# A change to a kernel

A Trainium2 kernel in raw Bass. Each change is traced through the code before it is run; then its result is given, and at the end why.

## The inputs

From the reference program:

~~~python
kernel_name = 'mk_macaron_d1_jaxref_r8_3f3598'
~~~

The reference program's inputs, by name, type and shape:

~~~text
L0_attn_x: float32 [2, 1024, 128]
L0_attn_q_w1: float32 [128, 128]
L0_attn_q_b1: float32 [128]
L0_attn_q_w2: float32 [128, 128]
L0_attn_q_b2: float32 [128]
L0_attn_k_w1: float32 [128, 128]
L0_attn_k_b1: float32 [128]
L0_attn_k_w2: float32 [128, 128]
L0_attn_k_b2: float32 [128]
L0_attn_v_w: float32 [128, 128]
L0_attn_v_b: float32 [128]
L0_attn_g_w: float32 [128, 128]
L0_attn_g_b: float32 [128]
L0_attn_p_w: float32 [128, 128]
L0_attn_p_b: float32 [128]
L0_ffn_cn_w1: float32 [128, 128]
L0_ffn_cn_b1: float32 [128]
L0_ffn_cn_w2: float32 [128, 64]
L0_ffn_cn_b2: float32 [64]
L0_ffn_cn_w3: float32 [64, 32]
L0_ffn_cn_b3: float32 [32]
L0_ffn_cn_w4: float32 [32, 1]
L0_ffn_cn_b4: float32 [1]
L0_ffn_gc_w1: float32 [128, 64]
L0_ffn_gc_b1: float32 [64]
L0_ffn_gc_w2: float32 [64, 32]
L0_ffn_gc_b2: float32 [32]
L0_ffn_gc_w3: float32 [32, 1]
L0_ffn_gc_b3: float32 [1]
L0_ffn_adaptive_range: float32 [1]
~~~

## The kernel

This version passes the check below. Parts that the changes do not touch are left out, as marked.

~~~python
import concourse.bass as bass
import concourse.mybir as mybir
from concourse.alu_op_type import AluOpType as ALU
from contextlib import ExitStack
B, N, D, H = 2, 1024, 128, 16
HD = D // H
SLOTS = B * N // D
T = N // SLOTS
GROUPS, GS = 4, SLOTS // 4
GW = GS * D
CYCLES = 3
ITEMS = CYCLES * GROUPS
SCALE = HD ** -0.5
EPS = 1e-5
EXP_TOP = 2.0 ** 60
BASE_COUPLING = 0.1
EARLY = dict(ident=(0, 128), w1=(128, 256), w1t=(256, 384), vec=(384, 400), sel=(400, 402))
# ... lines 18 to 23 stand in the diff
    return max(end for _, end in table.values())
def build(nc, x, early, net, att, rows, out):
    f32, bf16 = mybir.dt.float32, mybir.dt.bfloat16
    ACT = mybir.ActivationFunctionType
    scratch = nc.dram_tensor("x_mid_scratch", (B * N, D), f32).ap()
    with ExitStack() as ctx:
        def sb(name, shape, dt=f32):
            return ctx.enter_context(nc.sbuf_tensor(name, shape, dt))
        def sem(name):
            return ctx.enter_context(nc.semaphore(name))
        early_sb = sb("early_sb", [128, width(EARLY)])
# ... lines 35 to 41 left out
        def A(name):
            return att_sb[:, ATT[name][0]:ATT[name][1]]
        def vec(name, parts=128):
            at = EARLY["vec"][0] + VEC[name]
            return early_sb[0:parts, at:at + 1]
        ident = E("ident")
        derived = sb("derived", [128, 4])
        half_b4, half_gb3, range_07, range_03 = (derived[:, i:i + 1] for i in range(4))
        minus_half = sb("minus_half", [128, GS])
        ones_bf = sb("ones_bf", [128, 128], bf16)
# ... lines 52 to 59 left out
        x_mid = sb("x_mid", [128, SLOTS, D])
        x_att = sb("x_att", [128, SLOTS, D])
        x_out = sb("x_out", [128, SLOTS, D])
        ln = sb("ln", [128, SLOTS, D])
        tln = sb("tln", [128, SLOTS, D])
        lnT = sb("lnT", [128, SLOTS * D])
        pq = sb("pq", [128, SLOTS, 2, D])
        pre = sb("pre", [128, SLOTS, D])
        rot = sb("rot", [128, SLOTS, D])
        token_sum = sb("token_sum", [128, 2, GROUPS, B])
        stats = sb("stats", [128, 3 * GROUPS, GS, 6])
        moments = sb("moments", [128, 3 * GROUPS, GS, 2])
        small = sb("small", [128, 3 * GROUPS, 4, GS])
        h1 = sb("h1", [128, 2, GW])
# ... lines 74 to 80 stand in the diff
        h1q = sb("h1q", [128, B, SLOTS, T])
        h1k = sb("h1k", [128, B, SLOTS, T])
        vT = sb("vT", [128, B, SLOTS, T])
        gate = sb("gate", [128, SLOTS, D])
        qk = sb("qk", [128, 8, GS, D])
        am = sb("am", [128, B, D])
        ai = sb("ai", [128, B, D])
        zr = sb("zr", [128, B, D])
        zi = sb("zi", [128, B, D])
        mix = sb("mix", [128, B, D])
        og = sb("og", [128, H, SLOTS, HD])
        ogT = sb("ogT", [128, H, D])
        bank = [ctx.enter_context(nc.psum_tensor(f"bank{i}", [128, 512], f32)) for i in range(8)]
# ... lines 94 to 105 stand in the diff
            sem(n) for n in ("trans_done", "trans_read", "pq_done", "pq_read"))
        coupling_ready, rot_ready, finish_coef_ready, twisted_ready = (
            sem(n) for n in ("coupling_ready", "rot_ready", "finish_coef_ready", "twisted_ready"))
        pre_ready, l2_done, gelu2_done, l3_done, gelu3_done, l4_done, tanh_done = (
            sem(n) for n in ("pre_ready", "l2_done", "gelu2_done", "l3_done", "gelu3_done", "l4_done", "tanh_done"))
        gf_pe, gf_act, x_mid_ready, x_out_ready = (sem(n) for n in ("gf_pe", "gf_act", "x_mid_ready", "x_out_ready"))
        proj1_done, proj1_read, qk_done, exp_done, clamp_done, log_done, soft_done = (
            sem(n) for n in ("proj1_done", "proj1_read", "qk_done", "exp_done", "clamp_done", "log_done",
                             "soft_done"))
        a_done, am_ready, zsum_done, mix_ready, mixed_done, og_ready, proj_done, x_att_ready = (
            sem(n) for n in ("a_done", "am_ready", "zsum_done", "mix_ready", "mixed_done", "og_ready",
                             "proj_done", "x_att_ready"))
        def use_ln(f, g):
            return 24 * f + (0, 1, 3, 5)[g]
        def use_pre(f, s):
            return 24 * f + ((2, 4, 6, 7)[s] if s < GROUPS else GROUPS + s)
        def use_ln_att(g):
            return 16 + g
        def use_og(hg):
            return 20 + hg
        LN_SRC = [x_in, x_mid, x_att]
        def group(t, g):
            return t[:, GS * g:GS * g + GS]
        block = ctx.enter_context(nc.Block())
        @block.sync
        def _(sp):
# ... lines 132 to 137 left out
            for g in range(GROUPS):
                sp.wait_ge(x_mid_ready, g + 1)
                sp.dma_start(s_v[:, GS * g:GS * g + GS, :], group(x_mid, g)).then_inc(x_mid_stored, 16)
# ... lines 141 to 145 left out
            for g in range(GROUPS):
                sp.wait_ge(x_out_ready, g + 1)
                for b in range(B):
                    dst = out[N * b + GS * T * g:N * b + GS * T * (g + 1), :].rearrange("(h t) f -> t h f", t=T)
                    sp.dma_start(dst, x_out[T * b:T * b + T, GS * g:GS * g + GS, :]).then_inc(out_stored, 16)
            sp.wait_ge(out_stored, 16 * GROUPS * B)
        @block.gpsimd
        def _(pool):
            steps = [0]
            def then(ins):
# ... lines 156 to 211 stand in the diff
            then(nc.gpsimd.tensor_tensor(row_rest[:, :], row_rest[:, :], row_mid[:, :], ALU.subtract))
            then(nc.gpsimd.tensor_scalar(row_pick[:, :], row_hi[:, :], ident[0:3, 0:1], 0.0, ALU.mult, ALU.add))
            then(nc.gpsimd.tensor_scalar(row_part[:, :], row_mid[:, :], ident[0:3, 1:2], 0.0, ALU.mult, ALU.add))
            then(nc.gpsimd.tensor_tensor(row_pick[:, :], row_pick[:, :], row_part[:, :], ALU.add))
            then(nc.gpsimd.tensor_scalar(row_part[:, :], row_rest[:, :], ident[0:3, 2:3], 0.0, ALU.mult, ALU.add))
            nc.gpsimd.tensor_tensor(bias_rows[0:3, :], row_pick[:, :], row_part[:, :],
                                    ALU.add).then_inc(bias_rows_ready, 1)
# ... lines 219 to 233 stand in the diff
        def _(act):
            act.dma_start(early_sb[:, :], early).then_inc(early_loaded, 16)
            act.dma_start(net_sb[:, :], net).then_inc(net_loaded, 16)
            nc.scalar.preload_act_table_set("gelu_and_others")
            def take_transposed(use, dst, func=ACT.Identity, bias=0.0):
                act.wait_ge(trans_done, use + 1)
                nc.scalar.activation(dst, trans_ps[use % 2][:, :], func, bias=bias).then_inc(trans_read, 1)
            def gelu1(f, s):
                n = ITEMS * f + s
                if n >= 2:
                    act.wait_ge(l2_done, n - 1)
                take_transposed(use_pre(f, s), h1[:, n % 2], ACT.Gelu, vec("b1"))
            def gelu2(f, s):
                n = ITEMS * f + s
                act.wait_ge(l2_done, n + 1)
                if n >= 2:
                    act.wait_ge(l3_done, n - 1)
                nc.scalar.activation(h2[:, n % 2], l2_ps[:, 0:GW // 2], ACT.Gelu,
                                     bias=vec("b2")).then_inc(gelu2_done, 1)
            def gelu3(f, s):
                n = ITEMS * f + s
                act.wait_ge(l3_done, n + 1)
                if n >= 2:
                    act.wait_ge(l4_done, n - 1)
                nc.scalar.activation(h3[:, n % 2], l3_ps[:, 0:GW // 4], ACT.Gelu,
                                     bias=vec("b3")).then_inc(gelu3_done, 1)
            def tanh(f, s):
                n = ITEMS * f + s
                act.wait_ge(l4_done, n + 1)
                nc.scalar.activation(tf[:, n], l4_ps[:, 0:GS], ACT.Tanh, bias=half_b4, scale=0.5
                                     ).then_inc(tanh_done, 1)
            def take_ln(f, g):
                act.wait_ge(trans_done, use_ln(f, g) + 1)
                for b in range(B):
                    src = trans_ps[use_ln(f, g) % 2][:, :].rearrange("p (s b t) -> p b s t", s=GS, b=B)[:, b]
# ... lines 269 to 280 stand in the diff
                nc.scalar.activation(dst[:, :, 0:4:3], src[:, :, 2:0:-1], ACT.Identity)
                nc.scalar.activation(dst[:, :, 1:3], src[:, :, 3::-3], ACT.Identity,
                                     scale=-1.0).then_inc(tln_ready, 1)
            def context_step(f, k):
                act.wait_ge(gf_pe, 3 * f + k + 1)
                if k == 0:
                    ins = nc.scalar.activation(gf[0:64, f, 2:4], gf_ps[0:64, 8:10], ACT.Gelu, bias=vec("gc1", 64),
                                               scale=1.0 / N)
                elif k == 1:
                    wide = gf_ps[0:32, 16:18].unsqueeze(2).to_broadcast([32, B, T])
                    ins = nc.scalar.activation(g2x[:, f, :].rearrange("p (b t) -> p b t", b=B), wide, ACT.Gelu,
                                               bias=vec("gc2", 32))
                else:
# ... lines 294 to 340 stand in the diff
                    nc.scalar.activation(e, e, ACT.Ln, bias=1.0).then_inc(log_done, 1)
            nc.scalar.preload_act_table_set("gelu_and_others")
            for hg in range(GROUPS):
                take_transposed(use_og(hg), group(ogT, hg).rearrange("p h e -> p (h e)"))
            ffn(1)
        @block.vector
        def _(dve):
            steps = [0]
            def then(ins):
                steps[0] += 1
                ins.then_inc(dve_step, 1)
                dve.wait_ge(dve_step, steps[0])
            def bn_stats(n):
                layer, g = divmod(n, GROUPS)
                if layer == 0:
                    dve.wait_ge(x_loaded[g], 16)
                else:
                    dve.wait_ge((x_mid_ready, x_att_ready)[layer - 1], g + 1)
                for j in range(GS):
                    last = nc.vector.bn_stats(stats[:, n, j], LN_SRC[layer][:, GS * g + j])
                last.then_inc(stats_ready, 1)
                dve.wait_ge(stats_ready, n + 1)
                for j in range(GS):
                    last = nc.vector.bn_aggr(moments[:, n, j], stats[:, n, j])
                last.then_inc(moments_ready, 1)
            def normalise(g):
                dve.wait_ge(rstd_ready, g + 1)
                for j in range(GS):
                    last = nc.vector.tensor_scalar(ln[:, GS * g + j], x_in[:, GS * g + j],
# ... lines 370 to 387 stand in the diff
                    at = GS * g + j
                    if cycle == 1:
# ... lines 390 to 437 stand in the diff
            def mix_second(b):
                dve.wait_ge(zsum_done, b + 1)
                nc.vector.tensor_scalar(zr[:, b], bank[6 + b][:, D:2 * D], float(D), None, ALU.add)
                dve.wait_ge(am_ready, b + 1)
                then(nc.vector.tensor_tensor(ai[:, b], am[:, b], ident, ALU.add))
                then(nc.vector.reciprocal(zi[:, b], zr[:, b]))
                nc.vector.tensor_tensor(mix[:, b], ai[:, b], zi[:, b], ALU.mult).then_inc(mix_ready, 1)
            dve.wait_ge(att_loaded, 16)
            for n in range(8 + 3):
# ... lines 447 to 453 stand in the diff
                    nc.vector.tensor_scalar(e, e, EXP_TOP, None, ALU.min).then_inc(clamp_done, 1)
                if n == 8:
                    mix_first(0)
                if n == 9:
# ... lines 458 to 460 left out
            for g in range(GROUPS):
                dve.wait_ge(mixed_done, g + 1)
                nc.vector.tensor_tensor(og[:, :, GS * g:GS * g + GS, :].rearrange("p h j n -> p j h n"),
                                        bank[2 + g][:, :].rearrange("p (j h n) -> p j h n", j=GS, h=H),
                                        group(gate, g).rearrange("p j (h n) -> p j h n", h=H),
                                        ALU.mult).then_inc(og_ready, 1)
            dve.wait_ge(x_att_loaded, 16 * B)
            for hg in range(GROUPS):
                dve.wait_ge(proj_done, hg + 1)
# ... lines 470 to 484 stand in the diff
                pe.wait_ge(ln_ready, GROUPS * layer + g + 1)
                transpose_group(use, [ln[:, GS * g + j] for j in range(GS)])
            def products_pq(f, g):
                pe.wait_ge(trans_read, use_ln(f, g) + 1)
                for half in range(2):
                    if f or g:
                        pe.wait_ge(pq_read, 2 * (GROUPS * f + g) + half - 1)
                    for j in range(2):
                        at = D * (GS * g + 2 * half + j)
                        last = nc.tensor.matmul(pq_ps[half][:, 2 * D * j:2 * D * (j + 1)], lnT[:, at:at + D],
                                                early_sb[:, EARLY["w1"][0]:EARLY["w1t"][1]],
                                                start=True, stop=True)
                    last.then_inc(pq_done, 1)
            def transpose_pre(f, s):
                cycle, g = divmod(s, GROUPS)
# ... lines 500 to 509 stand in the diff
                if n:
                    pe.wait_ge(gelu2_done, n)
                if n == ITEMS:
                    pe.wait_ge(x_att_ready, 3)
                for half in range(2):
                    last = nc.tensor.matmul(l2_ps[64 * half:64 * half + 64, 0:GW // 2], W("w2"),
                                            h1[:, n % 2, GW // 2 * half:GW // 2 * (half + 1)],
                                            start=True, stop=True)
                last.then_inc(l2_done, 1)
            def layer3(f, s):
                n = ITEMS * f + s
                pe.wait_ge(gelu2_done, n + 1)
                if n:
                    pe.wait_ge(gelu3_done, n)
                if n == ITEMS:
                    pe.wait_ge(x_att_ready, 4)
                for half in range(2):
                    last = nc.tensor.matmul(l3_ps[64 * half:64 * half + 64, 0:D], W("w3"),
                                            h2[:, n % 2, D * half:D * half + D], start=True, stop=True)
                last.then_inc(l3_done, 1)
            def layer4(f, s):
                n = ITEMS * f + s
                pe.wait_ge(gelu3_done, n + 1)
                if n:
                    pe.wait_ge(tanh_done, n)
                nc.tensor.matmul(l4_ps[:, 0:GS], h3[:, n % 2], W("w4"), start=True, stop=True).then_inc(l4_done, 1)
            def context_step(f, k):
                if k == 0:
                    pe.wait_ge(trans_read, use_ln(f, GROUPS - 1) + 1)
                    for g in range(GROUPS):
                        ins = nc.tensor.matmul(gf_ps[0:64, 8:10], W("gc1"), token_sum[:, f, g],
                                               start=(g == 0), stop=(g == GROUPS - 1))
                else:
                    pe.wait_ge(gf_act, 3 * f + k)
                    if k == 1:
                        ins = nc.tensor.matmul(gf_ps[0:32, 16:18], W("gc2", 64), gf[0:64, f, 2:4],
                                               start=True, stop=True)
                    else:
                        ins = nc.tensor.matmul(gf_ps[:, 24:25], g2x[:, f], W("gc3", 32), start=True, stop=True)
# ... lines 549 to 573 stand in the diff
                                 start=True, stop=False, skip_group_check=True)
                for j, tile in enumerate(tiles):
# ... lines 576 to 597 stand in the diff
                       A("g")).then_inc(proj1_done, 1)
            def softplus_inputs(i):
# ... lines 600 to 612 stand in the diff
                if i == 0:
                    pe.wait_ge(tanh_done, ITEMS)
                for j in range(GS):
                    last = nc.tensor.matmul(bank[6 + b][:, 0:D], qk[:, 2 * i + 1, j], qk[:, 2 * i, j],
                                            start=(u == 0 and j == 0), stop=(u == 1 and j == GS - 1))
                if u == 1:
                    last.then_inc(a_done, 1)
            def z_sum(b):
                pe.wait_ge(am_ready, b + 1)
                nc.tensor.matmul(bank[6 + b][:, D:2 * D], A("ones"), am[:, b], start=True,
# ... lines 623 to 638 stand in the diff
                        last = nc.tensor.matmul(bank[2 + g][T * b:T * b + T, D * j:D * j + D],
                                                vT[:, b, GS * g + j, :], mix[:, b], start=True, stop=True)
                last.then_inc(mixed_done, 1)
            pe.wait_ge(og_ready, GROUPS)
# ... lines 643 to 645 left out
            for hg in range(GROUPS):
                if hg + 1 < GROUPS:
                    transpose_og(hg + 1)
                pe.wait_ge(trans_read, use_og(hg) + 1)
                biased(bank[2 + hg], "p", [ogT[:, GS * hg + j] for j in range(GS)], A("p")).then_inc(proj_done, 1)
            pe.wait_ge(x_att_ready, 2)
# ... lines 652 to 661 left out
    def put(dst, table, name, value, row=0, col=0):
# ... lines 663 to 674 left out
    for name, (value, times) in columns.items():
# ... lines 676 to 688 left out
    rows = np.tile(np.concatenate([a["attn_g_b"], a["attn_q_b2"], a["attn_k_b2"], a["attn_p_b"]])[None], (3, 1))
# ... lines 690 to 698 left out
~~~

## The check

Each version is built for the chip and then run in the instruction-level simulator with its race detector on. The run must end, and the outputs must be finite and agree with the reference within bounds. A version can fail by a data race, a semaphore race, a deadlock, NaN or inf, wrong values, a read of memory that it has not written, or a refusal by the build. The simulator fills memory that was never written with NaN and refuses most reads of bytes that still belong to an earlier tile. The race detector takes semaphore waits and drains, with what follows from them, as order. Queue order serves between TensorE's matmuls and transposes, except in the row-tile case below; on another engine it does not order a compute instruction's write after an earlier compute instruction's read, whatever the distance. It also counts as data races, when nothing orders them, two engines on one PSUM bank and 32-partition quadrant, reads included; two matmuls from different row tiles of one tiling mode into one bank and quadrant; and two Pool instructions in which different Q7 cores both read or both write the same 16 partitions, the cores being counted from each operand's start partition. A wait on an engine's compute instruction covers its earlier compute instructions. Most reads of SBUF or PSUM bytes last written under another tensor's name are refused, padding included.

## Change 1, to the kernel above

~~~diff
--- before.py
+++ after.py
@@ -18,6 +18,7 @@
 NET = dict(w2=(0, 64), w3=(64, 128), w4=(128, 132), gc1=(132, 196), gc2=(196, 228), gc3=(228, 229))
 ATT = dict(q1=(0, 128), k1=(128, 256), v=(256, 384), g=(384, 512), q2=(512, 640), k2=(640, 768),
            p=(768, 896), mask=(896, 1024), ones=(1024, 1152))
+C1, C2, PROD, SUM, AB2, TURN2, BASE, DIR, PART, AB3 = 0, 1, 2, 3, 4, 6, 8, 10, 12, 14
 VEC = dict(b1=0, b2=1, b3=2, q1=3, k1=4, v=5, b4=6, gc1=7, gc2=8, gc3=9, range=10)
 ROWS = dict(g=0, q2=1, k2=2, p=3)
 def width(table):
@@ -74,7 +75,7 @@
         h2 = sb("h2", [128, 2, GW // 2])
         h3 = sb("h3", [128, 2, GW // 4])
         tf = sb("tf", [128, 2 * ITEMS, GS])
-        coef = sb("coef", [128, 2 * GROUPS, 16, GS])
+        coef = sb("coef", [128, 2, 16, GROUPS, GS])
         gf = sb("gf", [128, 2, 8])
         g2x = sb("g2x", [32, 2, 128])
         alpha = sb("alpha", [128, 2])
@@ -94,12 +95,14 @@
         trans_ps = bank[0:2]
         pq_ps = bank[2:4]
         l2_ps, l3_ps, l4_ps, gf_ps = bank[4:8]
+        soft_ps = bank[2:6] + bank[0:2]
         x_loaded = [sem(f"x_loaded{g}") for g in range(GROUPS)]
         early_loaded, net_loaded, att_loaded, rows_loaded = (
             sem(n) for n in ("early_loaded", "net_loaded", "att_loaded", "rows_loaded"))
         x_mid_stored, x_att_loaded, out_stored = (sem(n) for n in ("x_mid_stored", "x_att_loaded", "out_stored"))
-        consts_ready, signs_ready, bias_rows_ready, pool_step, dve_step = (
-            sem(n) for n in ("consts_ready", "signs_ready", "bias_rows_ready", "pool_step", "dve_step"))
+        ones_ready, consts_ready, signs_ready, bias_rows_ready, pool_step, dve_step = (
+            sem(n) for n in ("ones_ready", "consts_ready", "signs_ready", "bias_rows_ready", "pool_step", "dve_step"))
+        alpha_ready, terms_ready, straight_ready = (sem(n) for n in ("alpha_ready", "terms_ready", "straight_ready"))
         stats_ready, moments_ready, rstd_ready, ln_ready, tln_ready = (
             sem(n) for n in ("stats_ready", "moments_ready", "rstd_ready", "ln_ready", "tln_ready"))
         trans_done, trans_read, pq_done, pq_read = (
@@ -156,56 +159,53 @@
                 steps[0] += 1
                 ins.then_inc(pool_step, 1)
                 pool.wait_ge(pool_step, steps[0])
-            def rstd(n, apply):
+            def rstd(n):
                 mv, o = moments[:, n], small[:, n]
                 pool.wait_ge(moments_ready, n + 1)
                 nc.gpsimd.tensor_scalar(o[:, 0], mv[:, :, 0], -1.0, 0.0, ALU.mult, ALU.add)
                 then(nc.gpsimd.tensor_scalar(o[:, 1], mv[:, :, 1], 1.0, EPS, ALU.mult, ALU.add))
                 then(nc.gpsimd.tensor_tensor(o[:, 2], o[:, 1], minus_half[:, :], ALU.pow))
-                ins = nc.gpsimd.tensor_tensor(o[:, 3], o[:, 2], o[:, 0], ALU.mult)
-                ins.then_inc(rstd_ready, 1)
-                if apply:
-                    pool.wait_ge(rstd_ready, n + 1)
-                    layer, g = divmod(n, GROUPS)
-                    for j in range(GS):
-                        last = nc.gpsimd.tensor_scalar(ln[:, GS * g + j], LN_SRC[layer][:, GS * g + j],
-                                                       o[:, 2, j:j + 1], o[:, 3, j:j + 1], ALU.mult, ALU.add)
-                    last.then_inc(ln_ready, 1)
+                nc.gpsimd.tensor_tensor(o[:, 3], o[:, 2], o[:, 0], ALU.mult).then_inc(rstd_ready, 1)
             def rotate(f, g):
-                pool.wait_ge(coupling_ready, ITEMS * f + g + 1)
+                pool.wait_ge(coupling_ready, 2 * GROUPS * f + g + 1)
                 for j in range(GS):
                     at = GS * g + j
-                    last = nc.gpsimd.tensor_scalar(rot[:, at], pq[:, at, 0], coef[:, GROUPS * f + g, 0, j:j + 1],
+                    last = nc.gpsimd.tensor_scalar(rot[:, at], pq[:, at, 0], coef[:, f, C1, g, j:j + 1],
                                                    -1.0, ALU.mult, ALU.mult)
                 then(last)
                 nc.gpsimd.tensor_tensor(group(rot, g), group(rot, g), group(pq, g)[:, :, 1],
                                         ALU.add).then_inc(rot_ready, 1)
+            def finish_terms(f):
+                def rows(first, count=1):
+                    return coef[:, f, first:first + count].rearrange("p r g j -> p r (g j)")
+                pool.wait_ge(coupling_ready, 2 * GROUPS * (f + 1))
+                pool.wait_ge(alpha_ready, f + 1)
+                nc.gpsimd.tensor_tensor(rows(PROD), rows(C1), rows(C2), ALU.mult)
+                then(nc.gpsimd.tensor_tensor(rows(SUM), rows(C1), rows(C2), ALU.add))
+                for row, src, by, plus in ((AB2, PROD, -0.5, 0.5), (AB2 + 1, SUM, 0.5, 0.0),
+                                           (TURN2, SUM, -0.5, 0.0), (TURN2 + 1, PROD, -0.5, 0.5)):
+                    last = nc.gpsimd.tensor_scalar(rows(row), rows(src), by, plus, ALU.mult, ALU.add)
+                then(last)
+                nc.gpsimd.tensor_scalar(rows(DIR, 2), rows(TURN2, 2), range_03, 0.0, ALU.mult, ALU.add)
+                then(nc.gpsimd.tensor_scalar(rows(BASE, 2), rows(TURN2, 2), alpha[:, f:f + 1], 0.0,
+                                             ALU.mult, ALU.add))
+                nc.gpsimd.tensor_tensor(rows(BASE, 2), rows(BASE, 2), rows(AB2, 2),
+                                        ALU.add).then_inc(terms_ready, 1)
             def scale_twisted(f, g):
                 pool.wait_ge(tln_ready, GROUPS * f + g + 1)
                 pool.wait_ge(finish_coef_ready, GROUPS * f + g + 1)
                 for j in range(GS):
                     t = tln[:, GS * g + j]
-                    last = nc.gpsimd.tensor_scalar(t, t, coef[:, GROUPS * f + g, 12, j:j + 1], 0.0,
+                    last = nc.gpsimd.tensor_scalar(t, t, coef[:, f, AB3 + 1, g, j:j + 1], 0.0,
                                                    ALU.mult, ALU.add)
                 last.then_inc(twisted_ready, 1)
             nc.gpsimd.memset(minus_half[:, :], -0.5)
-            nc.gpsimd.memset(ones_bf[:, :], 1.0)
+            nc.gpsimd.memset(ones_bf[:, :], 1.0).then_inc(ones_ready, 1)
             then(nc.gpsimd.memset(bias_rows[:, :], 0.0))
-            rstd(0, apply=False)
+            for g in range(GROUPS):
+                rstd(g)
+            pool.wait_ge(rows_loaded, 16)
             pool.wait_ge(early_loaded, 16)
-            pool.wait_ge(rstd_ready, 1)
-            for p in (0, 96):
-                m = early_sb[p:p + 32, EARLY["w1t"][0]:EARLY["w1t"][1]]
-                ins = nc.gpsimd.tensor_scalar(m, m, -1.0, 0.0, ALU.mult, ALU.add)
-                ins.then_inc(signs_ready, 1)
-            pool.wait_ge(signs_ready, 2)
-            nc.gpsimd.tensor_scalar(half_b4, vec("b4"), 0.5, 0.0, ALU.mult, ALU.add)
-            nc.gpsimd.tensor_scalar(half_gb3, vec("gc3"), 0.5, 0.0, ALU.mult, ALU.add)
-            nc.gpsimd.tensor_scalar(range_07, vec("range"), 0.7, 0.0, ALU.mult, ALU.add)
-            nc.gpsimd.tensor_scalar(range_03, vec("range"), 0.3, 0.0, ALU.mult, ALU.add).then_inc(consts_ready, 1)
-            for g in range(1, GROUPS):
-                rstd(g, apply=False)
-            pool.wait_ge(rows_loaded, 16)
             then(nc.gpsimd.tensor_copy(row_hi[:, :], rows_sb[:, :]))
             then(nc.gpsimd.tensor_tensor(row_rest[:, :], rows_sb[:, :], row_hi[:, :], ALU.subtract))
             then(nc.gpsimd.tensor_copy(row_mid[:, :], row_rest[:, :]))
@@ -219,15 +219,17 @@
             pool.wait_ge(bias_rows_ready, 1)
             for g in range(GROUPS):
                 rotate(0, g)
-            for g in range(GROUPS):
-                scale_twisted(0, g)
-                if g >= 1:
-                    rstd(GROUPS + g - 1, apply=True)
-            rstd(2 * GROUPS - 1, apply=True)
-            for g in range(GROUPS):
-                rstd(2 * GROUPS + g, apply=True)
+            finish_terms(0)
+            scale_twisted(0, 0)
+            for g in range(GROUPS):
+                if g + 1 < GROUPS:
+                    scale_twisted(0, g + 1)
+                rstd(GROUPS + g)
+            for g in range(GROUPS):
+                rstd(2 * GROUPS + g)
             for g in range(GROUPS):
                 rotate(1, g)
+            finish_terms(1)
             for g in range(GROUPS):
                 scale_twisted(1, g)
         @block.scalar
@@ -269,12 +271,14 @@
                     dst = lnT[:, GW * g:GW * g + GW].rearrange("p (s b t) -> p b s t", s=GS, b=B)[:, b]
                     last = nc.scalar.activation(dst, src, ACT.Identity, accum_out=token_sum[:, f, g, b:b + 1])
                 last.then_inc(trans_read, 1)
-            def take_pq(f, g):
-                for half in range(2):
-                    act.wait_ge(pq_done, 2 * (GROUPS * f + g) + half + 1)
-                    at = GS * g + 2 * half
-                    nc.scalar.activation(pq[:, at:at + 2].rearrange("p s k e -> p (s k e)"), pq_ps[half][:, :],
-                                         ACT.Identity).then_inc(pq_read, 1)
+            def normalise(n):
+                act.wait_ge(rstd_ready, n + 1)
+                layer, g = divmod(n, GROUPS)
+                act.wait_ge((x_mid_ready, x_att_ready)[layer - 1], g + 1)
+                for j in range(GS):
+                    last = nc.scalar.activation(ln[:, GS * g + j], LN_SRC[layer][:, GS * g + j], ACT.Identity,
+                                                scale=small[:, n, 2, j:j + 1], bias=small[:, n, 3, j:j + 1])
+                last.then_inc(ln_ready, 1)
             def twist(f, g):
                 src = group(ln, g).rearrange("p s (q e) -> p s q e", q=4)
                 dst = group(tln, g).rearrange("p s (q e) -> p s q e", q=4)
@@ -294,47 +298,75 @@
                     ins = nc.scalar.activation(gf[:, f, 6:7], gf_ps[:, 24:25], ACT.Tanh, bias=half_gb3, scale=0.5)
                 ins.then_inc(gf_act, 1)
             def ffn(f):
-                take_ln(f, 0)
-                for k in range(ITEMS + 4):
-                    if k + 1 < GROUPS:
-                        take_ln(f, k + 1)
-                    if k == GROUPS - 1:
-                        context_step(f, 0)
-                    if k < GROUPS:
-                        take_pq(f, k)
-                    if k == GROUPS - 1:
+                for g in range(2):
+                    if f:
+                        normalise(2 * GROUPS + g)
+                for g in range(2):
+                    take_ln(f, g)
+                for k in range(GROUPS):
+                    if k >= 1:
+                        gelu2(f, k - 1)
+                    gelu1(f, k)
+                    if k >= 2:
+                        tanh(f, k - 2)
+                    if k >= 1:
+                        gelu3(f, k - 1)
+                    if k == 2:
                         context_step(f, 1)
-                    if k == GROUPS:
-                        context_step(f, 2)
-                    if 1 <= k < ITEMS + 1:
-                        gelu1(f, k - 1)
-                    if k >= 4:
-                        tanh(f, k - 4)
-                    if 3 <= k < ITEMS + 3:
-                        gelu3(f, k - 3)
-                    if 2 <= k < ITEMS + 2:
-                        gelu2(f, k - 2)
-                    if ITEMS - GROUPS <= k < ITEMS:
-                        twist(f, k - (ITEMS - GROUPS))
+                    if k + 2 < GROUPS:
+                        if f:
+                            normalise(2 * GROUPS + k + 2)
+                        take_ln(f, k + 2)
+                    if k in (1, 2):
+                        context_step(f, 2 * k - 2)
+                gelu1(f, GROUPS)
+                for k in range(GROUPS, ITEMS + 2):
+                    if k < ITEMS + 1:
+                        gelu2(f, k - 1)
+                    tanh(f, k - 2)
+                    if k < ITEMS + 1:
+                        gelu3(f, k - 1)
+                    if k + 1 < ITEMS:
+                        gelu1(f, k + 1)
+                    if GROUPS <= k < 2 * GROUPS:
+                        twist(f, k - GROUPS)
             act.wait_ge(early_loaded, 16)
+            for dst, src, by in ((half_b4, "b4", 0.5), (half_gb3, "gc3", 0.5), (range_07, "range", 0.7),
+                                 (range_03, "range", 0.3)):
+                ins = nc.scalar.activation(dst, vec(src), ACT.Identity, scale=by)
+            ins.then_inc(consts_ready, 1)
+            for p in (0, 96):
+                m = early_sb[p:p + 32, EARLY["w1t"][0]:EARLY["w1t"][1]]
+                ins = nc.scalar.activation(m, m, ACT.Identity, scale=-1.0)
+            ins.then_inc(signs_ready, 1)
             act.wait_ge(consts_ready, 1)
             ffn(0)
-            for g in range(GROUPS):
-                take_transposed(use_ln_att(g), lnT[:, GW * g:GW * g + GW])
-                for i, (dst, bias) in enumerate(((h1q, vec("q1")), (h1k, vec("k1")), (vT, vec("v")), (gate, 0.0))):
-                    act.wait_ge(proj1_done, 4 * g + i + 1)
-                    if i == 3:
-                        d, src = group(dst, g).rearrange("p s e -> p (s e)"), bank[2 + i][:, :]
-                    else:
-                        d = dst[:, :, GS * g:GS * g + GS, :].rearrange("p b s t -> p s b t")
-                        src = bank[2 + i][:, :].rearrange("p (s b t) -> p s b t", s=GS, b=B)
-                    nc.scalar.activation(d, src, ACT.Gelu, bias=bias).then_inc(proj1_read, 1)
+            def take_proj1(g, i):
+                dst, bias = ((h1q, vec("q1")), (h1k, vec("k1")), (vT, vec("v")), (gate, 0.0))[i]
+                act.wait_ge(proj1_done, 4 * g + i + 1)
+                if i == 3:
+                    d, src = group(dst, g).rearrange("p s e -> p (s e)"), bank[2 + i][:, :]
+                else:
+                    d = dst[:, :, GS * g:GS * g + GS, :].rearrange("p b s t -> p s b t")
+                    src = bank[2 + i][:, :].rearrange("p (s b t) -> p s b t", s=GS, b=B)
+                nc.scalar.activation(d, src, ACT.Gelu, bias=bias).then_inc(proj1_read, 1)
+            normalise(GROUPS)
+            take_transposed(use_ln_att(0), lnT[:, 0:GW])
+            for g in range(GROUPS):
+                take_proj1(g, 0)
+                if g + 1 < GROUPS:
+                    normalise(GROUPS + g + 1)
+                take_proj1(g, 1)
+                take_proj1(g, 2)
+                if g + 1 < GROUPS:
+                    take_transposed(use_ln_att(g + 1), lnT[:, GW * (g + 1):GW * (g + 2)])
+                take_proj1(g, 3)
             nc.scalar.preload_act_table_set("natural_log_exp_and_others")
             for n in range(8 + 2):
                 if n < 8:
                     act.wait_ge(qk_done, n + 1)
                     e = qk[:, n].rearrange("p s e -> p (s e)")
-                    nc.scalar.activation(e, bank[2 + n % 4][:, :], ACT.Exp).then_inc(exp_done, 1)
+                    nc.scalar.activation(e, soft_ps[n % 6][:, :], ACT.Exp).then_inc(exp_done, 1)
                 if n >= 2:
                     act.wait_ge(clamp_done, n - 1)
                     e = qk[:, n - 2].rearrange("p s e -> p (s e)")
@@ -370,18 +402,18 @@
                                                    small[:, g, 2, j:j + 1], small[:, g, 3, j:j + 1],
                                                    ALU.mult, ALU.add)
                 last.then_inc(ln_ready, 1)
-            def cf(f, g, a, b=None):
-                c = coef[:, GROUPS * f + g]
-                return c[:, a] if b is None else c[:, a:b]
-            def coupling(f, s):
-                n = ITEMS * f + s
-                dve.wait_ge(tanh_done, n + 1)
-                nc.vector.tensor_scalar(cf(f, s % GROUPS, s // GROUPS), tf[:, n], range_03, alpha[:, f:f + 1],
-                                        ALU.mult, ALU.add).then_inc(coupling_ready, 1)
-                dve.wait_ge(coupling_ready, n + 1)
+            def take_pq(f, g):
+                for half in range(2):
+                    dve.wait_ge(pq_done, 2 * (GROUPS * f + g) + half + 1)
+                    at = GS * g + 2 * half
+                    nc.vector.tensor_copy(pq[:, at:at + 2].rearrange("p s k e -> p (s k e)"),
+                                          pq_ps[half][:, :]).then_inc(pq_read, 1)
             def update(f, s):
                 cycle, g = divmod(s, GROUPS)
-                coupling(f, s - GROUPS)
+                dve.wait_ge(tanh_done, ITEMS * f + s - GROUPS + 1)
+                nc.vector.tensor_scalar(coef[:, f, C1 + cycle - 1, g], tf[:, ITEMS * f + s - GROUPS], range_03,
+                                        alpha[:, f:f + 1], ALU.mult, ALU.add).then_inc(coupling_ready, 1)
+                dve.wait_ge(coupling_ready, 2 * GROUPS * f + s - GROUPS + 1)
                 if cycle == 2:
                     dve.wait_ge(rot_ready, GROUPS * f + g + 1)
                 for j in range(GS):
@@ -390,48 +422,59 @@
                         turn, base = pq[:, at, 1], pq[:, at, 0]
                     else:
                         turn, base = rot[:, at], pre[:, at]
-                    last = nc.vector.scalar_tensor_tensor(
-                        pre[:, at], turn, cf(f, g, cycle - 1)[:, j:j + 1], base, ALU.mult, ALU.add)
-                last.then_inc(pre_ready, 1)
-                if cycle == 2:
-                    nc.vector.tensor_tensor(cf(f, g, 3), cf(f, g, 0), cf(f, g, 1), ALU.mult)
-                    then(nc.vector.tensor_tensor(cf(f, g, 4), cf(f, g, 0), cf(f, g, 1), ALU.add))
-                    for row, src, by, plus in ((5, 3, -0.5, 0.5), (8, 3, -0.5, 0.5), (6, 4, 0.5, 0.0),
-                                               (7, 4, -0.5, 0.0)):
-                        nc.vector.tensor_scalar(cf(f, g, row), cf(f, g, src), by, plus, ALU.mult, ALU.add)
-            def finish(f, g):
+                    nc.vector.scalar_tensor_tensor(
+                        pre[:, at], turn, coef[:, f, C1 + cycle - 1, g, j:j + 1], base,
+                        ALU.mult, ALU.add).then_inc(pre_ready, 1)
+            def finish_coef(f, g):
+                dve.wait_ge(tanh_done, ITEMS * f + 2 * GROUPS + g + 1)
+                dve.wait_ge(terms_ready, f + 1)
+                t = tf[:, ITEMS * f + 2 * GROUPS + g].unsqueeze(1).to_broadcast([128, 2, GS])
+                then(nc.vector.tensor_tensor(coef[:, f, PART:PART + 2, g], coef[:, f, DIR:DIR + 2, g], t,
+                                             ALU.mult))
+                nc.vector.tensor_tensor(coef[:, f, AB3:AB3 + 2, g], coef[:, f, PART:PART + 2, g],
+                                        coef[:, f, BASE:BASE + 2, g], ALU.add).then_inc(finish_coef_ready, 1)
+            def finish_straight(f, g):
                 src, dst = ((x_in, x_mid), (x_att, x_out))[f]
-                coupling(f, 2 * GROUPS + g)
-                c3 = cf(f, g, 2).unsqueeze(1).to_broadcast([128, 2, GS])
-                then(nc.vector.tensor_tensor(cf(f, g, 9, 11), cf(f, g, 7, 9), c3, ALU.mult))
-                nc.vector.tensor_tensor(cf(f, g, 11, 13), cf(f, g, 5, 7), cf(f, g, 9, 11),
-                                        ALU.add).then_inc(finish_coef_ready, 1)
                 dve.wait_ge(finish_coef_ready, GROUPS * f + g + 1)
                 for j in range(GS):
                     at = GS * g + j
                     last = nc.vector.scalar_tensor_tensor(
-                        dst[:, at], ln[:, at], cf(f, g, 11)[:, j:j + 1], src[:, at], ALU.mult, ALU.add)
-                then(last)
+                        dst[:, at], ln[:, at], coef[:, f, AB3, g, j:j + 1], src[:, at], ALU.mult, ALU.add)
+                last.then_inc(straight_ready, 1)
+            def finish_twisted(f, g):
+                dst = (x_mid, x_out)[f]
+                dve.wait_ge(straight_ready, GROUPS * f + g + 1)
                 dve.wait_ge(twisted_ready, GROUPS * f + g + 1)
                 nc.vector.tensor_tensor(group(dst, g), group(dst, g), group(tln, g),
                                         ALU.add).then_inc((x_mid_ready, x_out_ready)[f], 1)
             def ffn_cycles(f):
                 dve.wait_ge(consts_ready, 1)
                 dve.wait_ge(gf_act, 3 * f + 3)
-                then(nc.vector.tensor_scalar(alpha[:, f:f + 1], gf[:, f, 6:7], range_07, BASE_COUPLING,
-                                             ALU.mult, ALU.add))
+                nc.vector.tensor_scalar(alpha[:, f:f + 1], gf[:, f, 6:7], range_07, BASE_COUPLING,
+                                        ALU.mult, ALU.add).then_inc(alpha_ready, 1)
+                dve.wait_ge(alpha_ready, f + 1)
                 for s in range(GROUPS, ITEMS):
                     update(f, s)
+                finish_coef(f, 0)
+                finish_straight(f, 0)
+                for g in range(GROUPS):
+                    if g + 1 < GROUPS:
+                        finish_coef(f, g + 1)
+                        finish_straight(f, g + 1)
+                    finish_twisted(f, g)
+                    if f == 0:
+                        bn_stats(GROUPS + g)
             bn_stats(0)
             bn_stats(1)
             for g in range(GROUPS):
                 normalise(g)
                 if g + 2 < GROUPS:
                     bn_stats(g + 2)
+                if g == 2:
+                    take_pq(0, 0)
+            for g in range(1, GROUPS):
+                take_pq(0, g)
             ffn_cycles(0)
-            for g in range(GROUPS):
-                finish(0, g)
-                bn_stats(GROUPS + g)
             def mix_first(b):
                 dve.wait_ge(a_done, b + 1)
                 nc.vector.tensor_tensor(am[:, b], bank[6 + b][:, 0:D], A("mask"), ALU.mult).then_inc(am_ready, 1)
@@ -447,7 +490,7 @@
                 if n >= 3:
                     dve.wait_ge(log_done, n - 2)
                     e = qk[:, n - 3].rearrange("p s e -> p (s e)")
-                    nc.vector.tensor_tensor(e, e, bank[2 + (n - 3) % 4][:, :], ALU.max).then_inc(soft_done, 1)
+                    nc.vector.tensor_tensor(e, e, soft_ps[(n - 3) % 6][:, :], ALU.max).then_inc(soft_done, 1)
                 if n < 8:
                     dve.wait_ge(exp_done, n + 1)
                     e = qk[:, n].rearrange("p s e -> p (s e)")
@@ -470,15 +513,20 @@
                 r = group(x_att, hg).rearrange("p h e -> p (h e)")
                 nc.vector.tensor_tensor(r, bank[2 + hg][:, :], r, ALU.add).then_inc(x_att_ready, 1)
                 bn_stats(2 * GROUPS + hg)
+            for g in range(GROUPS):
+                take_pq(1, g)
             ffn_cycles(1)
-            for g in range(GROUPS):
-                finish(1, g)
         @block.tensor
         def _(pe):
-            def transpose_group(use, tiles):
+            def keep_warm(free_bank, times):
+                for _ in range(times):
+                    nc.tensor.matmul(free_bank[:, 0:128], ones_bf[:, :], ones_bf[:, :], start=True, stop=True)
+            def transpose_group(use, tiles, first_ready=None):
                 if use >= 2:
                     pe.wait_ge(trans_read, use - 1)
                 for j, tile in enumerate(tiles):
+                    if first_ready is not None:
+                        pe.wait_ge(pre_ready, first_ready + j)
                     last = nc.tensor.transpose(trans_ps[use % 2][:, D * j:D * j + D], tile, ident)
                 last.then_inc(trans_done, 1)
             def transpose_ln(layer, g, use):
@@ -500,10 +548,10 @@
                 if cycle == 0:
                     pe.wait_ge(pq_read, 2 * (GROUPS * f + g) + 2)
                     tiles = [pq[:, GS * g + j, 0] for j in range(GS)]
+                    transpose_group(use_pre(f, s), tiles)
                 else:
-                    pe.wait_ge(pre_ready, 2 * GROUPS * f + s - GROUPS + 1)
                     tiles = [pre[:, GS * g + j] for j in range(GS)]
-                transpose_group(use_pre(f, s), tiles)
+                    transpose_group(use_pre(f, s), tiles, first_ready=GS * (2 * GROUPS * f + s - GROUPS) + 1)
             def layer2(f, s):
                 n = ITEMS * f + s
                 pe.wait_ge(trans_read, use_pre(f, s) + 1)
@@ -549,25 +597,32 @@
                 ins.then_inc(gf_pe, 1)
             def ffn(f):
                 transpose_ln(2 * f, 0, use_ln(f, 0))
-                for k in range(ITEMS + 4):
+                transpose_ln(2 * f, 1, use_ln(f, 1))
+                products_pq(f, 0)
+                for k in range(GROUPS):
+                    transpose_pre(f, k)
+                    if k >= 2:
+                        layer4(f, k - 2)
+                    if k >= 1:
+                        layer3(f, k - 1)
+                    if k == 2:
+                        context_step(f, 1)
+                    if k + 2 < GROUPS:
+                        transpose_ln(2 * f, k + 2, use_ln(f, k + 2))
                     if k + 1 < GROUPS:
-                        transpose_ln(2 * f, k + 1, use_ln(f, k + 1))
-                    if k == GROUPS - 1:
-                        context_step(f, 0)
-                    if k < GROUPS:
-                        products_pq(f, k)
-                    if k == GROUPS - 1:
-                        context_step(f, 1)
-                    if k == GROUPS:
-                        context_step(f, 2)
-                    if 1 <= k < ITEMS + 1:
-                        transpose_pre(f, k - 1)
-                    if k >= 4:
-                        layer4(f, k - 4)
-                    if 3 <= k < ITEMS + 3:
-                        layer3(f, k - 3)
-                    if 2 <= k < ITEMS + 2:
-                        layer2(f, k - 2)
+                        products_pq(f, k + 1)
+                    if k in (1, 2):
+                        context_step(f, 2 * k - 2)
+                    layer2(f, k)
+                transpose_pre(f, GROUPS)
+                for k in range(GROUPS, ITEMS + 2):
+                    if k < ITEMS + 1:
+                        layer3(f, k - 1)
+                    layer4(f, k - 2)
+                    if k < ITEMS:
+                        layer2(f, k)
+                    if k + 1 < ITEMS:
+                        transpose_pre(f, k + 1)
             def biased(dst, row, tiles, weights):
                 bias = bias_rows[:, D * ROWS[row]:D * ROWS[row] + D].unsqueeze(1).to_broadcast([128, GS, D])
                 nc.tensor.matmul(dst[:, :].rearrange("p (j e) -> p j e", j=GS), ones_bf[:, :], bias,
@@ -576,22 +631,26 @@
                     last = nc.tensor.matmul(dst[:, D * j:D * j + D], tile, weights, start=False,
                                             stop=(j == GS - 1), skip_group_check=True)
                 return last
+            pe.wait_ge(ones_ready, 1)
+            keep_warm(gf_ps, 50)
             pe.wait_ge(early_loaded, 16)
             pe.wait_ge(net_loaded, 16)
-            pe.wait_ge(signs_ready, 2)
+            pe.wait_ge(signs_ready, 1)
             ffn(0)
             pe.wait_ge(gelu2_done, ITEMS)
             pe.wait_ge(gelu3_done, ITEMS)
             pe.wait_ge(att_loaded, 16)
             pe.wait_ge(bias_rows_ready, 1)
-            for g in range(GROUPS):
-                transpose_ln(1, g, use_ln_att(g))
+            transpose_ln(1, 0, use_ln_att(0))
+            for g in range(GROUPS):
                 pe.wait_ge(trans_read, use_ln_att(g) + 1)
                 for i, name in enumerate(("q1", "k1", "v")):
                     if g:
                         pe.wait_ge(proj1_read, 4 * (g - 1) + i + 1)
                     nc.tensor.matmul(bank[2 + i][:, :], A(name), lnT[:, GW * g:GW * g + GW],
                                      start=True, stop=True).then_inc(proj1_done, 1)
+                if g + 1 < GROUPS:
+                    transpose_ln(1, g + 1, use_ln_att(g + 1))
                 if g:
                     pe.wait_ge(proj1_read, 4 * g)
                 biased(bank[5], "g", [lnT[:, D * (GS * g + j):D * (GS * g + j + 1)] for j in range(GS)],
@@ -600,13 +659,15 @@
                 b, u = divmod(i, 2)
                 for x_, (h, row) in enumerate(((h1q, "q2"), (h1k, "k2"))):
                     n = 2 * i + x_
-                    if i < 2:
+                    if i == 2:
+                        pe.wait_ge(trans_read, use_ln_att(GROUPS - 1) + 1)
+                    elif i < 2:
                         pe.wait_ge(proj1_read, 4 * (GROUPS - 1) + n + 1)
                     else:
-                        pe.wait_ge(soft_done, n - 3)
+                        pe.wait_ge(soft_done, n - 5)
                     tiles = [h[:, b, 8 * u + 2 * j:8 * u + 2 * j + 2, :].rearrange("p s t -> p (s t)")
                              for j in range(GS)]
-                    biased(bank[2 + n % 4], row, tiles, A(row)).then_inc(qk_done, 1)
+                    biased(soft_ps[n % 6], row, tiles, A(row)).then_inc(qk_done, 1)
             def product_qk(i):
                 b, u = divmod(i, 2)
                 pe.wait_ge(soft_done, 2 * i + 2)
@@ -623,16 +684,16 @@
                                  stop=True).then_inc(zsum_done, 1)
             softplus_inputs(0)
             softplus_inputs(1)
+            softplus_inputs(2)
             product_qk(0)
-            softplus_inputs(2)
+            softplus_inputs(3)
             product_qk(1)
-            softplus_inputs(3)
             z_sum(0)
             product_qk(2)
             product_qk(3)
             z_sum(1)
             for g in range(GROUPS):
-                pe.wait_ge(soft_done, 4 + g + 1)
+                pe.wait_ge(soft_done, 8)
                 pe.wait_ge(mix_ready, B)
                 for j in range(GS):
                     for b in range(B):
~~~

### Trace

1. The hunks in order.
- Row constants C1..AB3 for `coef`.
- `coef` becomes [128, 2, 16, GROUPS, GS].
- `soft_ps` = banks 2,3,4,5,0,1; new semaphores `ones_ready`, `alpha_ready`, `terms_ready`, `straight_ready`.
- Pool: `rstd` loses `apply`, `finish_terms` is new, and the derived constants and sign flip go; Pool order changes.
- ACT: `take_pq` becomes `normalise(n)`; the `ffn` order is new; constants and signs are now on ACT; `take_proj1` interleaves; Exp reads `soft_ps[n % 6]`.
- DVE: `take_pq`, one `pre_ready` per tile, `finish_coef`, `finish_straight`, `finish_twisted`, `bn_stats` inside `ffn_cycles`.
- PE: `keep_warm` into bank 7, a wait per tile in the transposes, a new `ffn` order, attention order, and softplus over six banks.

2. `coef` rows: C1=0, C2=1, PROD=2, SUM=3, AB2=4-5, TURN2=6-7, BASE=8-9, DIR=10-11, PART=12-13, AB3=14-15. That is 16 rows with no overlap. The old result was rows 5-6 + rows 7-8 × (t·range_03 + alpha). The new one is DIR·t + BASE, with DIR = TURN2·range_03 and BASE = TURN2·alpha + AB2. TURN2 = (-0.5·SUM, 0.5-0.5·PROD) and AB2 = (0.5-0.5·PROD, 0.5·SUM) match old rows 7-8 and 5-6. Values agree.

3. Is `finish_terms` ordered? It waits `coupling_ready` ≥ 8(f+1), with eight increments per f (s=4..11), and `alpha_ready` ≥ f+1. PROD is covered by `then` on SUM; the four rows by `then(last)`; DIR precedes the `then` on BASE; `terms_ready` comes last. `range_03` is ACT's, but DVE waited `consts_ready` before any coupling. Operands start at partition 0 with all 128 partitions, so each core keeps its own. Closed.

4. Coupling counts: `update` waits 8f + s - 4 + 1, so s=4 gives 1, s=11 gives 8, and f=1 s=4 gives 9. `rotate(f,g)` waits 8f+g+1, the cycle-1 increment of group g. `pre_ready` is 4 per update; `first_ready` = 4(8f+s-4)+1, giving 1..4 for s=4, 29..32 for s=11, 33 for f=1 s=4. They agree.

5. Constants on ACT: after `early_loaded`, four writes, then two in-place flips on partitions 0-31 and 96-127 (start 96, 32 partitions, SBUF). `signs_ready` now reaches 1 and PE waits 1; a wait on the second covers the first. ACT waits `consts_ready` before `tanh` reads `half_b4`; DVE waits it too. Pool still waits `early_loaded` before `ident[0:3, ...]`. Identity is in the active gelu set, since the Trainium skill's ScalarE page lists cheap functions as filler in every set.

6. `keep_warm`: `ones_bf` is memset by Pool with `ones_ready`, and PE waits 1. It writes gf_ps[:, 0:128] with start and stop. Later context products start afresh in the same bank on PE, which completes matmuls in order. ACT reads only after `gf_pe`. Closed.

7. Transpose order, PE f=0: ln0 (use 0), ln1 (1), pre0 (2), ln2 (3), pre1 (4), ln3 (5), pre2 (6), pre3 (7), pre4 (8). ACT takes 0,1, gelu1(0)=2, ln2=3, gelu1(1)=4, ln3=5, gelu1(2)=6, gelu1(3)=7, gelu1(4)=8. Same order, so `use+1` counts hold.

8. Does k=1 deadlock? PE: pre1 needs pq_read 4 (DVE `take_pq(0,1)`, which needs products_pq(0,1) issued at k=0), then layer3(0) needs gelu2_done 1, ln3 needs trans_read 4, products(2) needs pq_read 3 and 4, context 0 needs trans_read 6, layer2(1). ACT: gelu2(0) needs l2_done 1 (PE k=0), gelu1(1), gelu3(0) needs l3_done 1, take_ln(3), context 0. Each is supplied earlier. At k=2, PE's context 1 needs gf_act 1 and context 2 needs gf_act 2; ACT runs 1 then 2 after gelu3(1), which layer3(1) has served. DVE's `take_pq(0,0)` follows normalise(2), which needs only rstd 3.

9. Middle trip, k=7: pre8 needs update(8): tanh_done 5 from ACT k=6, whose layer4(4) is PE k=6, and rot_ready 1 from Pool after coupling 1. Last trips: k=12 has layer3(11), layer4(10) against gelu2(11), tanh(10), gelu3(11); k=13 has layer4(11) against tanh(11). They pair.

10. Tail: DVE runs coef0, straight0, coef1, straight1, twisted0, bn_stats(4). Pool runs scale 0, scale 1, rstd(4). Scale 1 needs finish_coef_ready 2, which precedes twisted0. rstd(4) needs moments 5, after twisted0. No cycle. `straight_ready` waits cover the x_mid write before the in-place add.

11. `normalise(n)` on ACT: does it overwrite `ln` under a reader? For n=4+g it waits x_mid_ready g+1; behind that lie DVE's straight read and, through tln_ready and twisted_ready, ACT's own twist read. For n=8+g the reader was PE's layer-1 transpose, whose trans_done ACT waited. The f=1 twist reads ACT's own `ln`: ACT to ln_ready to PE to trans_done to ACT orders it. `small` is covered by rstd_ready. ln_ready counts pass from DVE (1..4) to ACT (5..12) in order.

12. `take_pq` left ACT, so ACT lost its `pq_done` waits. Does ACT then overwrite lnT while PE reads it? ACT's later trans_done waits are on PE instructions after those products, and cover them. DVE rewriting `pq` at f=1: Pool's read is behind rot_ready, PE's behind tanh_done. Banks 2 and 3 at f=1: PE waits x_att_ready 2; layers 2 and 3 wait 3 and 4 for banks 4 and 5.

13. Attention: PE issues q1,k1,v(g), transpose g+1, then waits proj1_read 4g and does the biased product. ACT: take 0, normalise g+1, take 1, 2, transposed g+1, take 3. PE's transpose needs ln_ready from before take 1; PE at g=1 needs trans_read 18, preceding take 3 of g=0, whose product is already issued. No cycle.

14. Six softplus banks: n=4,5 in banks 0,1 after trans_read 20, all transposes read. n=6,7 reuse banks 2,3 after soft_done 1,2. ACT at n and DVE at n-3 differ modulo 6. product_qk(0) needs soft_done 2, reached with n<6 issued; product_qk(1) needs 4 before mix_first(0) at n=8. The mixed loop waits soft_done 8, so banks 2-5 are free, and the later og transposes into banks 0,1 follow it. Part of the DVE loop (lines 458-460) is left out.

15. f=1 on ACT: normalise 8,9, ln 24,25, gelu1 (26), normalise 10. PE pre0 needs pq_read 10, from DVE after its x_att loop, which depends on earlier PE projections and on `x_att_loaded`. Fine.

16. No fault stands. The riskiest new access is ACT's write of `ln` in `normalise`, closed by `act.wait_ge((x_mid_ready, x_att_ready)[layer - 1], g + 1)` and the trans_done chain. The forecast is a pass.

Verdict before the run: it passes the check (chance of passing: 88 in 100).

### Result

The version passed the check.

## Why change 1 passed

A near version deadlocked:

~~~text
DeadlockException: Deadlock detected!
simulate(): machine quiescent with 27 timeline(s) still parked — deadlock:
  core 0 I-1431: parked on SemWait { wait: SyncWait { sync_type: semaphore, id: 135, ant_name: Some("gelu2_done"), wait_mode: sem_ge_imm, wait_value: Some(4), wait_reg: None }, receive_overhead_ns: 12 }
  core 0 I-151: parked on SemWait { wait: SyncWait { sync_type: semaphore, id: 129, ant_name: Some("coupling_ready"), wait_mode: sem_ge_imm, wait_value: Some(3), wait_reg: None }, receive_overhead_ns: 35 }
[cut]
~~~

From that version to this one:

~~~diff
--- before.py
+++ after.py
@@ -322,11 +322,11 @@
                 gelu1(f, GROUPS)
                 for k in range(GROUPS, ITEMS + 2):
+                    if k < ITEMS + 1:
+                        gelu2(f, k - 1)
                     tanh(f, k - 2)
                     if k < ITEMS + 1:
-                        gelu2(f, k - 1)
+                        gelu3(f, k - 1)
                     if k + 1 < ITEMS:
                         gelu1(f, k + 1)
-                    if k < ITEMS + 1:
-                        gelu3(f, k - 1)
                     if GROUPS <= k < 2 * GROUPS:
                         twist(f, k - GROUPS)
~~~

The riskiest place is the steady loop that pairs PE and ACT. For each `k` from `GROUPS` to `ITEMS`, PE issues `layer3(f, k - 1)`, then `layer4(f, k - 2)`. `layer3` waits `pe.wait_ge(gelu2_done, n + 1)`, and ACT's `tanh` waits `act.wait_ge(l4_done, n + 1)`. ACT must therefore issue `gelu2(f, k - 1)` before `tanh(f, k - 2)`, and this version does. At k=4, gelu2(3) needs l2_done 4 from the previous PE trip; it raises gelu2_done to 4, so layer3(3) and layer4(2) run and tanh(2) gets l4_done 3.

The near version issued `tanh(f, k - 2)` first. At k=4 tanh(2) waits for l4_done 3, whose layer4(2) is queued behind layer3(3), which waits for gelu2_done 4; that is gelu2(3), queued behind tanh(2). The message shows exactly that wait, `gelu2_done` at 4. Its `coupling_ready` wait at 3 is likely Pool's `rotate(0, 2)`, starved because `update(0, 6)` needs tanh_done 3. The ACT wait is not in the printed part.

The order gelu1 against gelu3 was also swapped; by the code it closes no cycle alone (not run). The rule comes from the code: each engine meets its waits in issue order.

On a chip. No chip run of this version is shown, and a pass in the simulator leaves that open.

The trace in hindsight. Step 9 decided it: it lists gelu2, tanh, gelu3 in the order issued and finds that "They pair". It ran k=7, 12 and 13 but skipped k=4, the first trip of the steady loop, and did not say that layer3 stands ahead of layer4 on PE, so that gelu2 must stand ahead of tanh. The real risk is thus closed only in part. Steps 8, 10 and 13 weigh the other cross-engine orders with counts that recompute correctly. The pass settles, for the simulator, the ordering claims of steps 11, 12 and 14; step 14 rested partly on the left-out lines 458-460.

To carry over. When a change reorders a software pipeline across two in-order engines, take the first trip of the steady loop and check that each engine issues every producer before any wait that depends, through the other engine's queue, on that producer.
